# A change to a kernel

A Trainium2 kernel in Tile for eight cores. Each change is traced through the code before it is run; then its result is given, and at the end why.

## The inputs

From the reference program:

~~~python
kernel_name = 'mk_seq_postln_d1_jaxref_r8_1ee1c7'
~~~

The reference program's inputs, by name, type and shape, before any split over the cores:

~~~text
L0_attn_x: bfloat16 [16, 256, 128]
L0_attn_Wq: bfloat16 [128, 128]
L0_attn_Wk: bfloat16 [128, 128]
L0_attn_Wv: bfloat16 [128, 128]
L0_attn_Wo: bfloat16 [128, 128]
L0_attn_bo: bfloat16 [128]
L0_ffn_ln1_g: bfloat16 [128]
L0_ffn_ln1_b: bfloat16 [128]
L0_ffn_ln2_g: bfloat16 [128]
L0_ffn_ln2_b: bfloat16 [128]
L0_ffn_wq: bfloat16 [128, 128]
L0_ffn_bq: bfloat16 [128]
L0_ffn_wk: bfloat16 [128, 128]
L0_ffn_bk: bfloat16 [128]
L0_ffn_wv: bfloat16 [128, 128]
L0_ffn_bv: bfloat16 [128]
L0_ffn_wo: bfloat16 [128, 128]
L0_ffn_bo: bfloat16 [128]
L0_ffn_gate_w: bfloat16 [128, 8]
L0_ffn_gate_b: bfloat16 [8]
L0_ffn_w1: bfloat16 [8, 128, 512]
L0_ffn_b1: bfloat16 [8, 512]
L0_ffn_w2: bfloat16 [8, 512, 128]
L0_ffn_b2: bfloat16 [8, 128]
~~~

## The kernel

This version passes the check below.

~~~python
import contextlib
import numpy as np
from concourse import mybir
BF = mybir.dt.bfloat16
FH = mybir.dt.float16
F32 = mybir.dt.float32
ACTF = mybir.ActivationFunctionType
ALU = mybir.AluOpType
AX = mybir.AxisListType
P = 128
EPS = 1e-5
SCALE = 8.0 ** -0.5
SHIFT = -32.0
BIG = 1e30
def input_shard_spec():
    return {"L0_attn_x": (("core_a", "core_b", "hbm"), None, None)}
def kernel(tc, ins, outs):
    nc = tc.nc
    a = lambda n: ins["L0_attn_" + n]
    f = lambda n: ins["L0_ffn_" + n]
    out = outs[0]
    with contextlib.ExitStack() as st:
        const = st.enter_context(tc.sbuf_pool(name="const", bufs=1))
        work = st.enter_context(tc.sbuf_pool(name="work", bufs=2))
        ppool = st.enter_context(tc.sbuf_pool(name="ppool", bufs=12))
        midp = st.enter_context(tc.sbuf_pool(name="midp", bufs=4))
        psS = st.enter_context(tc.psum_pool(name="psS", bufs=3))
        psO = st.enter_context(tc.psum_pool(name="psO", bufs=2))
        psG = st.enter_context(tc.psum_pool(name="psG", bufs=3))
        ctab = np.zeros((P, 12), np.float32)
        for p in range(P):
            ctab[p, (p // 8) % 4] = 1.0
        ctab[:, 4:12] = 8.0 - np.arange(8)
        ctab_d = nc.inline_tensor(ctab)
        identb = const.tile([P, P], BF, name="identb")
        identh = const.tile([P, P], FH, name="identh")
        for t in (identb, identh):
            nc.gpsimd.memset(t[:], 0.0)
            nc.gpsimd.affine_select(
                out=t[:], in_=t[:], compare_op=ALU.not_equal, fill=1.0, base=0, pattern=[[-1, P]], channel_multiplier=1
            )
        MASK_PE = (0,1,2,3,4,5,6,7)
        maskneg = const.tile([P, P], BF, name="maskneg")
        nc.gpsimd.memset(maskneg[:], 0.0)
        nc.gpsimd.affine_select(
            out=maskneg[:],
            in_=maskneg[:],
            compare_op=ALU.is_ge,
            fill=-BIG,
            base=0,
            pattern=[[1, P]],
            channel_multiplier=-1,
        )
        wz = const.tile([P, 512], BF, name="wz")
        nc.vector.memset(wz[:].bitcast(F32), 0.0)
        KTq = []
        for b in range(2):
            t = const.tile([P, 4, 256], FH, name=f"KTq{b}")
            nc.vector.memset(t[:].rearrange("p j k -> p (j k)").bitcast(F32), 0.0)
            KTq.append(t)
        x_sb = const.tile([P, 4, P], BF, name="x_sb")
        xv = a("x").rearrange("b (c p) d -> p b c d", p=P)
        nc.sync.dma_start(out=x_sb[:, 0:2, :], in_=xv[:, 0])
        W = {}
        ct = const.tile([P, 12], F32, name="ct")
        for nm, eng in (("Wq", nc.sync), ("Wk", nc.scalar), (None, nc.sync), ("Wv", nc.scalar)):
            if nm is None:
                eng.dma_start(out=ct[:], in_=ctab_d[:, :])
                continue
            W[nm] = const.tile([P, P], BF, name="W_" + nm)
            eng.dma_start(out=W[nm][:], in_=a(nm)[:, :])
        hm, ew = ct[:, 0:4], ct[:, 4:12]
        nc.sync.dma_start(out=x_sb[:, 2:4, :], in_=xv[:, 1])
        W["Wo"] = const.tile([P, P], BF, name="W_Wo")
        nc.sync.dma_start(out=W["Wo"][:], in_=a("Wo")[:, :])
        def row_bc(src, n, name, eng):
            t = const.tile([P, n], BF, name=name)
            eng.dma_start(out=t[:], in_=src.rearrange("(o n) -> o n", o=1).broadcast_to([P, n]))
            return t
        bo_bc = row_bc(a("bo"), P, "bo_bc", nc.sync)
        col = {}
        def ld_col(nm):
            col[nm] = const.tile([P, 1], BF, name="c_" + nm)
            nc.sync.dma_start(out=col[nm][:], in_=f(nm).rearrange("(p o) -> p o", o=1))
        ld_col("ln1_g")
        ld_col("ln1_b")
        for nm in ("wk", "wq", "wv", "wo"):
            W[nm] = const.tile([P, P], BF, name="W_" + nm)
            nc.sync.dma_start(out=W[nm][:], in_=f(nm)[:, :])
            if nm == "wk":
                ld_col("bk")
            if nm == "wq":
                ld_col("bq")
        bv_bc = row_bc(f("bv"), P, "bv_bc", nc.sync)
        bof_bc = row_bc(f("bo"), P, "bof_bc", nc.sync)
        ld_col("ln2_g")
        ld_col("ln2_b")
        gb_bc = row_bc(f("gate_b"), 8, "gb_bc", nc.sync)
        gw = const.tile([P, 8], BF, name="gw")
        nc.sync.dma_start(out=gw[:], in_=f("gate_w")[:, :])
        w1 = const.tile([P, 8, 512], BF, name="w1")
        w2 = const.tile([P, 8, 4, P], BF, name="w2")
        b2 = const.tile([8, P], BF, name="b2")
        V = {}
        for L in range(2):
            for b in range(2):
                V[L, b] = const.tile([P, 2, 16, 9], FH, name=f"V{L}{b}")
                nc.gpsimd.memset(V[L, b][:, :, :, 8:9], 1.0)
        ones = const.tile([P, P], BF, name="ones")
        nc.gpsimd.memset(ones[:], 1.0 / P)
        mhalf = const.tile([P, 4], F32, name="mhalf")
        nc.gpsimd.memset(mhalf[:], -0.5)
        nc.sync.dma_start(out=b2[:], in_=f("b2")[:, :])
        b1r = const.tile([32, P], BF, name="b1r")
        nc.sync.dma_start(out=b1r[:], in_=f("b1").rearrange("e (c f) -> (e c) f", f=P))
        for q in range(4):
            nc.sync.dma_start(out=w1[:, 2 * q : 2 * q + 2], in_=f("w1")[2 * q : 2 * q + 2].rearrange("e h f -> h e f"))
            nc.sync.dma_start(
                out=w2[:, 2 * q : 2 * q + 2], in_=f("w2")[2 * q : 2 * q + 2].rearrange("e (c f) h -> f e c h", f=P)
            )
        ohp = []
        for u in range(4):
            t = const.tile([P, P], BF, name=f"ohp{u}")
            nc.gpsimd.memset(t[:], 0.0)
            ohp.append(t)
        def mm(o, l, r, start=True, stop=True):
            nc.tensor.matmul(o, l, r, start=start, stop=stop, skip_group_check=True)
        def transposed(src, ident, dt, n):
            ps = psG.tile([P, n, P], dt, name="tp", tag="G")
            for t in range(n):
                nc.tensor.transpose(ps[:, t, :], src[:, t, :], ident[:])
            return ps[:].rearrange("p t q -> p (t q)")
        quad = [slice(32 * j, 32 * j + 32) for j in range(4)]
        QK = {}
        def qkv0(b, hT):
            QT = work.tile([P, 256], FH, name="QT", tag="QT")
            QTm = work.tile([P, 4, 256], FH, name="QTm", tag="QTm")
            pq = psG.tile([P, 256], F32, name="q", tag="G")
            mm(pq[:], W["Wq"][:], hT[:])
            pk = psG.tile([P, 256], F32, name="k", tag="G")
            mm(pk[:], W["Wk"][:], hT[:])
            nc.vector.tensor_copy(QT[:], pq[:])
            if b == 0:
                for j in range(4):
                    nc.scalar.activation(KTq[b][quad[j], j], pk[quad[j]], ACTF.Copy)
                for i in range(4):
                    nc.vector.tensor_scalar(QTm[:, i], QT[:], hm[:, i : i + 1], None, ALU.mult)
            else:
                KT = work.tile([P, 256], FH, name="KT", tag="KT")
                nc.vector.tensor_copy(KT[:], pk[:])
                nc.vector.tensor_copy(KTq[b][quad[0], 0], KT[quad[0]])
                for i in range(4):
                    nc.vector.tensor_scalar(QTm[:, i], QT[:], hm[:, i : i + 1], None, ALU.mult)
                for j in range(1, 4):
                    nc.vector.tensor_copy(KTq[b][quad[j], j], KT[quad[j]])
            QK[0, b] = (QTm, KTq[b])
            yield
            pv = psG.tile([P, 2, P], F32, name="vps", tag="G")
            for t in range(2):
                mm(pv[:, t], hT[:, t * P : (t + 1) * P], W["Wv"][:])
            nc.vector.tensor_copy(V[0, b][:, :, :, 0:8], pv[:].rearrange("p t (h d) -> p t h d", d=8))
            yield
        def qkv1(b, t, hT):
            if t == 0:
                QK[1, b] = (work.tile([P, 4, 256], FH, name="QTm1", tag="QTm1"), KTq[b])
            QTm = QK[1, b][0]
            ts = slice(t * P, (t + 1) * P)
            pqk = psG.tile([P, 2, P], F32, name="qk", tag="G")
            mm(pqk[:, 1], W["wk"][:], hT[:, ts])
            mm(pqk[:, 0], W["wq"][:], hT[:, ts])
            KT = work.tile([P, P], FH, name="KT1", tag="KT1")
            nc.vector.tensor_scalar(KT[:], pqk[:, 1], col["bk"][:], None, ALU.add)
            QT = work.tile([P, P], FH, name="QT1", tag="QT1")
            nc.vector.tensor_scalar(QT[:], pqk[:, 0], col["bq"][:], None, ALU.add)
            nc.vector.tensor_copy(KTq[b][quad[0], 0, ts], KT[quad[0]])
            for j in range(1, 4):
                nc.gpsimd.tensor_copy(KTq[b][quad[j], j, ts], KT[quad[j]])
            for i in range(4):
                nc.vector.tensor_scalar(QTm[:, i, ts], QT[:], hm[:, i : i + 1], None, ALU.mult)
            yield
            pv = psG.tile([P, P], F32, name="vps", tag="G")
            mm(pv[:], ones[:], bv_bc[:], stop=False)
            mm(pv[:], hT[:, ts], W["wv"][:], start=False)
            o_ap = V[1, b][:, t, :, 0:8]
            src = pv[:].rearrange("p (h d) -> p h d", d=8)
            if b == 0:
                nc.scalar.activation(o_ap, src, ACTF.Copy)
            else:
                nc.vector.tensor_copy(o_ap, src)
            yield
        recs = const.tile([P, 8, 16], F32, name="recs")
        nrec = [0]
        def normalize(O, nq):
            n0 = nrec[0]
            nrec[0] = (n0 + nq) % 8
            rec = recs[:, n0 : n0 + nq]
            nc.vector.reciprocal(rec, O[:, :, :, 8])
            ctx = work.tile([P, nq, P], FH, name="ctx", tag="ctx")
            for t in range(nq):
                nc.vector.tensor_tensor(
                    ctx[:, t].rearrange("p (h d) -> p h d", d=8),
                    O[:, t, :, 0:8],
                    rec[:, t].unsqueeze(2).broadcast_to([P, 16, 8]),
                    ALU.mult,
                )
            return ctx
        def proj_out(ret, ctx, n, wo, res, bias):
            ps = psG.tile([P, n, P], F32, name="po", tag="G")
            for t in range(n):
                mm(ps[:, t], *res(t), start=(t == 0), stop=False)
                mm(ps[:, t], ones[:], bias[:], start=False, stop=False)
            ctxT = work.tile([P, n * P], FH, name="ctxT", tag="ctxT")
            nc.vector.tensor_copy(ctxT[:], transposed(ctx, identh, FH, n))
            yield
            for t in range(n):
                mm(ps[:, t], ctxT[:, t * P : (t + 1) * P], wo[:], start=False)
            ret.append(ps)
            yield
        def ln_stats(y, n):
            mv = work.tile([P, n, 2], F32, name="mv", tag="mv")
            for t in range(n):
                bn = work.tile([P, 6], F32, name="bn", tag="bn")
                nc.vector.bn_stats(bn[:], y[:, t])
                nc.vector.bn_aggr(mv[:, t], bn[:])
            return mv
        def exps(S, **kw):
            Pt = ppool.tile([P, 4, P], BF, name="Pt", tag="Pt")
            nc.scalar.activation(Pt[:].rearrange("p c q -> p (c q)"), S[:], ACTF.Exp, scale=SCALE, **kw)
            return Pt
        def causal(v, pat):
            nc.gpsimd.affine_select(
                out=v, in_=v, compare_op=ALU.is_ge, fill=0.0, base=0, pattern=pat + [[1, P]], channel_multiplier=-1
            )
        OO, PP = {}, {}
        def S_step(s, part=None):
            L, v = divmod(s, 8) if s < 8 else (1, s - 8)
            u, j = divmod(v, 4)
            b = u if L == 0 else u // 2
            qt = u % 2
            QTm, Kq = QK[L, b]
            tiles = PP.setdefault(s, {})
            if L == 0:
                src = [(kt, q) for kt, q in ((0, 0), (0, 1), (1, 1))]
            else:
                src = [(kt, qt) for kt in range(2)]
            for n, (kt, q) in enumerate(src):
                if part is not None and n != part:
                    continue
                S = psS.tile([P, 512], F32, name="S", tag="S")
                on_pe = L == 0 and kt == q and s in MASK_PE
                if on_pe:
                    mm(S[:], identb[:], maskneg[:].unsqueeze(1).broadcast_to([P, 4, P]), stop=False)
                mm(S[:], Kq[:, j, kt * P : (kt + 1) * P], QTm[:, :, q * P : (q + 1) * P], start=not on_pe)
                if L == 0:
                    Pt = exps(S)
                    if kt == q and not on_pe:
                        causal(Pt[:], [[0, 4]])
                else:
                    Pt = exps(S, bias=SHIFT)
                tiles[n] = Pt
        def warm(rhs=None):
            rhs = wz[:] if rhs is None else rhs
            t = psS.tile([P, 512], F32, name="warm", tag="S")
            n = rhs.shape[-1]
            mm(t[:, 0:n], rhs[:, 0:P], rhs)
        def PV_step(s, part=None):
            L, v = divmod(s, 8) if s < 8 else (1, s - 8)
            u, j = divmod(v, 4)
            b = u if L == 0 else u // 2
            Vt = V[L, b]
            T = PP[s]
            for t in range(2) if L == 0 else range(1):
                if part is not None and t != part:
                    continue
                key = (0, u, t) if L == 0 else (1, u)
                if j == 0:
                    OO[key] = psO.tile([P, 1, 16, 9], F32, name="O", tag="O")
                O = OO[key]
                for i in range(4):
                    h = 4 * j + i
                    if L == 0 and t == 0:
                        mm(O[:, 0, h], T[0][:, i], Vt[:, 0, h])
                    else:
                        lo, hi = (1, 2) if L == 0 else (0, 1)
                        mm(O[:, 0, h], T[lo][:, i], Vt[:, 0, h], stop=False)
                        mm(O[:, 0, h], T[hi][:, i], Vt[:, 1, h], start=False)
        live = {}
        x1s, lows = [None] * 2, {}
        def stage_a(b):
            xT = work.tile([P, 256], BF, name="xT", tag="xT")
            live["x"] = xT[:]
            nc.vector.tensor_copy(xT[:], transposed(x_sb[:, 2 * b : 2 * b + 2], identb, BF, 2))
            yield
            yield from qkv0(b, xT)
        def stage_c(b, t):
            ctx = normalize(OO[0, b, t], 1)
            ret = []
            yield from proj_out(ret, ctx, 1, W["Wo"], lambda _: (identb[:], x_sb[:, 2 * b + t]), bo_bc)
            ps = ret[0]
            if t == 0:
                lows[b] = (
                    work.tile([P, 2, 2], F32, name="mvc", tag="mvc"),
                    work.tile([P, 2], F32, name="q", tag="q"),
                    work.tile([P, 2], F32, name="r", tag="r"),
                    work.tile([P, 2, P], FH, name="xh", tag="xh"),
                    work.tile([P, 256], FH, name="hT", tag="hT"),
                )
            mv, q, r, xh, hT = lows[b]
            bn = work.tile([P, 6], F32, name="bn", tag="bn")
            nc.vector.bn_stats(bn[:], ps[:, 0])
            nc.vector.bn_aggr(mv[:, t], bn[:])
            nc.vector.tensor_scalar(q[:, t : t + 1], mv[:, t, 1:2], 1.0 + EPS, EPS * EPS, ALU.mult, ALU.add)
            nc.gpsimd.tensor_tensor(r[:, t : t + 1], q[:, t : t + 1], mhalf[:, 0:1], ALU.pow)
            nc.vector.tensor_scalar(xh[:, t], ps[:, 0], mv[:, t, 0:1], r[:, t : t + 1], ALU.subtract, ALU.mult)
            ts = slice(t * P, (t + 1) * P)
            nc.vector.tensor_scalar(
                hT[:, ts],
                transposed(xh[:, t : t + 1], identh, FH, 1),
                col["ln1_g"][:],
                col["ln1_b"][:],
                ALU.mult,
                ALU.add,
            )
            live["xh"], live["hT"] = xh[:, t], hT[:, ts]
            yield
            yield from qkv1(b, t, hT)
        def stage_c2(b):
            mv, q, r, xh, _ = lows[b]
            r0 = work.tile([P, 2], F32, name="r0", tag="r0")
            nc.vector.tensor_scalar(r0[:], mv[:, :, 1], EPS, None, ALU.add)
            nc.gpsimd.tensor_tensor(r0[:], r0[:], mhalf[:, 0:2], ALU.pow)
            nc.gpsimd.tensor_tensor(r[:], r[:], q[:], ALU.mult)
            nc.gpsimd.tensor_tensor(r0[:], r0[:], r[:], ALU.mult)
            x1 = const.tile([P, 2, P], FH, name=f"x1_{b}")
            for t in range(2):
                (nc.vector if b == 0 else nc.gpsimd).tensor_scalar(x1[:, t], xh[:, t], r0[:, t : t + 1], None, ALU.mult)
            x1s[b] = x1
        def rstd(mv):
            r = work.tile([P, 1], F32, name="r2", tag="r2")
            nc.vector.tensor_scalar(r[:], mv[:, 0, 1:2], EPS, None, ALU.add)
            nc.gpsimd.tensor_tensor(r[:], r[:], mhalf[:, 0:1], ALU.pow)
            return r
        G = {}
        def stage_e(u):
            b, qt = u // 2, u % 2
            ctx = normalize(OO[1, u], 1)
            ret = []
            yield from proj_out(ret, ctx, 1, W["wo"], lambda t: (identh[:], x1s[b][:, qt]), bof_bc)
            ps = ret[0]
            mv = ln_stats(ps, 1)
            r = rstd(mv)
            xh = work.tile([P, 1, P], FH, name="xh2", tag="xh2")
            nc.vector.tensor_scalar(xh[:, 0], ps[:, 0], mv[:, 0, 0:1], r[:], ALU.subtract, ALU.mult)
            x12 = const.tile([P, P], FH, name=f"x12{u}")
            nc.vector.tensor_tensor(x12[:], ps[:, 0], x1s[b][:, qt], ALU.add)
            hT = const.tile([P, P], FH, name=f"h2T{u}")
            nc.vector.tensor_scalar(
                hT[:], transposed(xh, identh, FH, 1), col["ln2_g"][:], col["ln2_b"][:], ALU.mult, ALU.add
            )
            ohT = const.tile([P, P], BF, name=f"ohT{u}")
            G[u] = (hT, ohp[u], ohT, x12)
            yield
            lg = psG.tile([P, 8], F32, name="lgp", tag="G")
            mm(lg[:], ones[:], gb_bc[:], stop=False)
            mm(lg[:], hT[:], gw[:], start=False)
            mx = work.tile([P, 1], F32, name="mx", tag="mx")
            nc.vector.tensor_reduce(out=mx[:], in_=lg[:], axis=AX.X, op=ALU.max)
            cand = work.tile([P, 8], F32, name="cand", tag="cand")
            nc.vector.scalar_tensor_tensor(cand[:], lg[:], mx[:], ew, ALU.is_ge, ALU.mult)
            mx2 = work.tile([P, 1], F32, name="mx2", tag="mx2")
            nc.vector.tensor_reduce(out=mx2[:], in_=cand[:], axis=AX.X, op=ALU.max)
            nc.vector.tensor_scalar(ohp[u][:, 0:8], cand[:], mx2[:], None, ALU.is_equal)
            yield
            nc.vector.tensor_copy(ohT[:], transposed(ohp[u][:].unsqueeze(1), identb, BF, 1))
            yield
        ON_DVE = {0: (0, 2, 4, 6), 1: (0, 3, 6), 2: (0, 3, 6), 3: (0, 3, 6)}
        b1T = const.tile([P, 8, 4], F32, name="b1T")
        nb1 = const.tile([P, 8, 4], BF, name="nb1")
        b1b = const.tile([P, 8, 4], BF, name="b1b")
        cst = {}
        cstT = {}
        for k in (0, 1):
            cst[k] = const.tile([P, P], FH, name=f"cst{k}")
            nc.gpsimd.memset(cst[k][:], 0.0)
            cstT[k] = const.tile([P, 8], FH, name=f"cstT{k}")
            nc.gpsimd.memset(cstT[k][:], 0.0)
        def b1_consts():
            ps = psG.tile([P, 32], BF, name="b1ps", tag="G")
            nc.tensor.transpose(ps[:], b1r[:], identb[0:32, 0:32])
            nc.vector.tensor_copy(b1T[:].rearrange("p e c -> p (e c)"), ps[:])
            nc.gpsimd.tensor_copy(b1b[:], b1T[:])
            nc.gpsimd.tensor_scalar(nb1[:], b1T[:], -1.0, None, ALU.mult)
        def moe_consts():
            pc = psG.tile([P, 8], F32, name="pc", tag="G")
            for e in range(8):
                for fc in range(4):
                    mm(pc[:, e : e + 1], w2[:, e, fc], b1b[:, e, fc : fc + 1], start=(e + fc == 0), stop=(fc == 3))
            nc.vector.tensor_copy(cstT[0][:, 0:7:2], pc[:, 0:7:2])
            nc.vector.tensor_copy(cstT[1][:, 0:7:3], pc[:, 0:7:3])
            yield
            for k in (0, 1):
                pt = psG.tile([8, P], FH, name="pt", tag="G")
                nc.tensor.transpose(pt[:], cstT[k][:], identh[:])
                nc.vector.tensor_tensor(cst[k][0:8], pt[:], b2[:], ALU.add)
            yield
        yms = {}
        mids, Ys = {}, {}
        def Z_step(k):
            u, e = divmod(k, 8)
            hT = G[u][0]
            z = psS.tile([P, 512], F32, name="z", tag="S")[:].rearrange("p (c t) -> p c t", c=4)
            for fc in range(4):
                mm(z[:, fc], w1[:, e, fc * P : (fc + 1) * P], hT[:], start=(fc == 0))
            mid = midp.tile([P, 4, P], BF, name="mid", tag="mid")
            if e in ON_DVE[u]:
                nc.vector.tensor_tensor(mid[:], z, nb1[:, e].unsqueeze(2).broadcast_to([P, 4, P]), ALU.max)
            else:
                for fc in range(4):
                    nc.scalar.activation(mid[:, fc], z[:, fc], ACTF.Relu, bias=b1T[:, e, fc : fc + 1])
            mids[k] = mid
        def D_step(k):
            u, e = divmod(k, 8)
            if e == 0:
                yms[u] = work.tile([P, 8, P], FH, name="ym", tag="ym")
            if e % 4 == 0:
                Ys[u] = psO.tile([P, 4, P], F32, name="Y", tag="O")
            Y, mid = Ys[u], mids.pop(k)
            for fc in range(4):
                mm(Y[:, e % 4], mid[:, fc], w2[:, e, fc], start=(e % 4 == 0 and fc == 0), stop=(fc == 3))
            if e % 4 == 3:
                g = e // 4
                oh = G[u][1]
                nc.vector.tensor_tensor(
                    yms[u][:, 4 * g : 4 * g + 4], Y[:], oh[:, 4 * g : 4 * g + 4].unsqueeze(2).broadcast_to([P, 4, P]), ALU.mult
                )
        def moe_out(u, hT, oh, ohT, x12, o):
            ym = yms[u]
            fin = psG.tile([P, P], F32, name="fin", tag="G")
            mm(fin[:], identh[:], x12[:], stop=False)
            mm(fin[:], ohT[:], cst[0 if u == 0 else 1][:], start=False, stop=False)
            for e in range(8):
                mm(fin[:], identh[:], ym[:, e], start=False, stop=(e == 7))
            mv = ln_stats(fin[:].unsqueeze(1), 1)
            r = rstd(mv)
            nc.vector.tensor_scalar(o, fin[:], mv[:, 0, 0:1], r[:], ALU.subtract, ALU.mult)
        o_tiles = []
        for u in range(4):
            o_tiles.append(const.tile([P, 1, P + 2 if u == 1 else P], BF, name=f"o_{u}"))
        okc = o_tiles[1][:, 0, P : P + 1]
        nc.gpsimd.memset(o_tiles[1][:, 0, P:], 1.0)
        def safe_check():
            clip = work.tile([P, P], F32, name="clip", tag="clip")
            rv = recs[:].rearrange("p t h -> p (t h)")
            nc.gpsimd.tensor_scalar(clip[:], rv, 1.0 / BIG, BIG, ALU.max, ALU.min)
            ok = work.tile([P, P], BF, name="ok", tag="ok")
            nc.vector.tensor_tensor(ok[:], clip[:], rv, ALU.is_equal)
            nc.vector.tensor_reduce(out=okc, in_=ok[:], axis=AX.X, op=ALU.min)
        gens = {"a0": stage_a(0), "a1": stage_a(1), **{f"c{b}{t}": stage_c(b, t) for b in range(2) for t in range(2)}}
        for u in range(4):
            gens[f"e{u}"] = stage_e(u)
        gens["mc"] = moe_consts()
        def run(prog):
            for tok in prog.split():
                if tok in gens:
                    next(gens[tok])
                elif tok[0] == "S":
                    n = tok[1:].rstrip("abc")
                    for part in tok[1 + len(n) :] or [None]:
                        S_step(int(n), part and "abc".index(part))
                elif tok[0] == "W":
                    n, _, k = tok[1:].partition(".")
                    for _ in range(int(n)):
                        warm(live[k] if k else None)
                elif tok[0] == "P":
                    n = tok[1:].rstrip("ab")
                    PV_step(int(n), "ab".index(tok[-1]) if len(n) < len(tok) - 1 else None)
                elif tok[0] == "Z":
                    Z_step(int(tok[1:]))
                elif tok[0] == "D":
                    D_step(int(tok[1:]))
                elif tok[0] == "f":
                    u = int(tok[1:])
                    moe_out(u, *G[u], o_tiles[u][:, 0, 0:P])
                elif tok == "x0" or tok == "x1":
                    stage_c2(int(tok[1]))
                elif tok == "ck":
                    safe_check()
                elif tok == "b1c":
                    b1_consts()
                elif tok == "c32":
                    for nm in ("bk", "bq"):
                        t = const.tile([P, 1], F32, name="c32_" + nm)
                        nc.gpsimd.tensor_copy(t[:], col[nm][:])
                        col[nm + "32"] = t
                else:
                    raise ValueError(tok)
        with tc.manual_schedule(engines={mybir.EngineType.PE}):
            run("W4 a0 a0 W2.x S0a S1a a0 a1 S2a P0a S3a P1a a1")
        run("c32 S0b S0c P2a S1b S1c P3a S2b P0b c00 S2c a1 S3b P1b S3c c00 P2b S4a S4b P3b c00 c01 S4c S5a c00 S5b c01 S5c c00 P4a S6a P4b c01")
        run("S6b P5a S6c P5b c01 S7a P6a S7b P6b c01 S7c S8a S9a P7a S10a P7b S11a")
        run("c10 S8b c10 S9b c11 P8 S10b c10 P9 c11 S11b c10 P10 c11 S12 P11 c10 c11 S13 P12 c11 b1c x0")
        run("S14 P13 e0 e0 S15 P14 S16 x1 P15 e0 e0 S17 P16 e1 e1 e0")
        run("S18 P17 Z0 S19 Z1 D0 P18 e1 e1 S20 Z2 D1 P19 e2 e2 e1 S21 Z3 D2 P20 mc mc S22 Z4 D3 P21")
        run("S23 Z5 D4 P22 e2 e2 P23 Z6 D5 e3 e3 e2 Z7 D6 Z8 D7 Z9 D8 Z10 D9 e3 e3 Z11 D10 Z12 D11 e3 Z13 D12")
        run("Z14 D13 Z15 D14 Z16 D15 f0 Z17 ck D16 Z18 D17 f1")
        run("Z19 D18 Z20 D19 Z21 D20 Z22 D21 Z23 D22 Z24 D23 Z25 D24 Z26 D25 f2")
        run("Z27 D26 Z28 D27 Z29 D28 Z30 D29 Z31 D30 D31 f3")
        def exact_attention(L, b):
            QTm, Kq = QK[L, b]
            Vt = V[L, b]
            Os = []
            for qt in range(2):
                O = psO.tile([P, 1, 16, 9], F32, name="Ox", tag="O")
                Os.append(O)
                for h in range(16):
                    j, i = divmod(h, 4)
                    S = psS.tile([P, 512], F32, name="S", tag="S")
                    mm(S[:, 0:256], QTm[:, i, qt * P : (qt + 1) * P], Kq[:, j, :])
                    sb = work.tile([P, 256], F32, name="sb", tag="sb")
                    nc.vector.tensor_copy(sb[:], S[:, 0:256])
                    if L == 0:
                        nc.gpsimd.affine_select(
                            out=sb[:],
                            in_=sb[:],
                            compare_op=ALU.is_ge,
                            fill=-BIG,
                            base=qt * P,
                            pattern=[[-1, 256]],
                            channel_multiplier=1,
                        )
                    m = work.tile([P, 1], F32, name="rm", tag="rm")
                    nc.vector.tensor_reduce(out=m[:], in_=sb[:], axis=AX.X, op=ALU.max)
                    nb = work.tile([P, 1], F32, name="nb", tag="nb")
                    nc.vector.tensor_scalar(nb[:], m[:], -SCALE, None, ALU.mult)
                    pe = work.tile([P, 2, P], BF, name="pe", tag="pe")
                    nc.scalar.activation(
                        pe[:].rearrange("p c k -> p (c k)"), sb[:], ACTF.Exp, scale=SCALE, bias=nb[:]
                    )
                    pT = work.tile([P, 256], BF, name="pT", tag="pT")
                    nc.vector.tensor_copy(pT[:], transposed(pe, identb, BF, 2))
                    o = O[:, 0, h]
                    mm(o, pT[:, 0:P], Vt[:, 0, h], stop=False)
                    mm(o, pT[:, P : 2 * P], Vt[:, 1, h], start=False)
            return Os
        ov = out.rearrange("(r b) (c p) d -> b c p r d", b=2, p=P)
        def gather(tiles, nm):
            ev = [const.tile([P, 8, t.shape[-1]], BF, name=f"{nm}{u}") for u, t in enumerate(tiles)]
            with tc.collective(replica_groups=[list(range(8))], shared_outs=[e[:] for e in ev], sems=4) as cc:
                for u in range(4):
                    cc.remote_dma_broadcast_einops(
                        ev[u][:], tiles[u][:, 0], remote_sem=cc.sems[u], repeat="R p f -> S p R f"
                    )
                for u in range(4):
                    cc.wait_inc(cc.sems[u], 16, acquire=[ev[u][:]])
            for u in range(4):
                nc.sync.dma_start(out=ov[u // 2, u % 2], in_=ev[u][:, :, 0:P])
            return ev
        ev = gather(o_tiles, "ev")
        pf = psG.tile([1, 8], F32, name="pf", tag="G")
        mm(pf[:], ones[:, 0:1], ev[1][:, :, P])
        mn = work.tile([1, 1], F32, name="mn", tag="mn")
        nc.vector.tensor_reduce(out=mn[:], in_=pf[:], axis=AX.X, op=ALU.min)
        flag = work.tile([1, 1], mybir.dt.int32, name="flag", tag="flag")
        nc.vector.tensor_scalar(flag[:], mn[:], 1.0, None, ALU.not_equal)
        unsafe = nc.values_load(flag[:], min_val=0, max_val=1)
        with tc.If(unsafe > 0, preferred_fallthrough_block=False):
            xo = [const.tile([P, 1, P], BF, name=f"xo_{u}") for u in range(4)]
            for b in range(2):
                for _ in stage_a(b):
                    pass
                Os = exact_attention(0, b)
                for t in range(2):
                    OO[0, b, t] = Os[t]
                    for _ in stage_c(b, t):
                        pass
                stage_c2(b)
                Os = exact_attention(1, b)
                for qt in range(2):
                    OO[1, 2 * b + qt] = Os[qt]
                    for _ in stage_e(2 * b + qt):
                        pass
            for u in range(4):
                for k in range(8 * u, 8 * u + 8):
                    Z_step(k)
                    D_step(k)
                moe_out(u, *G[u], xo[u][:, 0])
            gather(xo, "xev")
~~~

## The check

Each version is built for the chip and then run in the instruction-level simulator with its race detector on. The run must end, and the outputs must be finite and agree with the reference within bounds. A version can fail by a data race, a semaphore race, a deadlock, NaN or inf, wrong values, a read of memory that it has not written, or a refusal by the build. The simulator fills memory that was never written with NaN and refuses most reads of bytes that still belong to an earlier tile. Tile gives a tile its slot at its first write; tiles of one tag take their slots in the order in which the code first writes them, while other ready work may be reordered; a deadlock over slots is found when the kernel is built.

## Change 1, to the kernel above

~~~diff
--- before.py
+++ after.py
@@ -497,11 +497,10 @@
         with tc.manual_schedule(engines={mybir.EngineType.PE}):
             run("W4 a0 a0 W2.x S0a S1a a0 a1 S2a P0a S3a P1a a1")
         run("c32 S0b S0c P2a S1b S1c P3a S2b P0b c00 S2c a1 S3b P1b S3c c00 P2b S4a S4b P3b c00 c01 S4c S5a c00 S5b c01 S5c c00 P4a S6a P4b c01")
-        run("S6b P5a S6c P5b c01 S7a P6a S7b P6b c01 S7c S8a S9a P7a S10a P7b S11a")
-        run("c10 S8b c10 S9b c11 P8 S10b c10 P9 c11 S11b c10 P10 c11 S12 P11 c10 c11 S13 P12 c11 b1c x0")
-        run("S14 P13 e0 e0 S15 P14 S16 x1 P15 e0 e0 S17 P16 e1 e1 e0")
-        run("S18 P17 Z0 S19 Z1 D0 P18 e1 e1 S20 Z2 D1 P19 e2 e2 e1 S21 Z3 D2 P20 mc mc S22 Z4 D3 P21")
-        run("S23 Z5 D4 P22 e2 e2 P23 Z6 D5 e3 e3 e2 Z7 D6 Z8 D7 Z9 D8 Z10 D9 e3 e3 Z11 D10 Z12 D11 e3 Z13 D12")
+        run("S6b P5a S6c P5b c01 S7a P6a S7b P6b c01 S7c S8a P7a S9a P7b c10 S10a c11 S11a")
+        run("c10 S8b c11 S9b c10 P8 S10b c11 P9 c10 S11b c11 P10 c10 x0 S12 c11 P11 e0 S13 e0 P12 b1c S14 P13 e0 S15 P14 x1 e0 S16 P15 e0")
+        run("S17 e1 P16 e1 e1 Z0 S18 e1 P17 e1 Z1 D0 S19")
+        run("P18 Z2 D1 S20 Z3 D2 P19 e2 S21 e2 Z4 D3 P20 S22 Z5 D4 mc mc P21 S23 e2 e2 Z6 D5 P22 e2 Z7 D6 P23 Z8 D7 e3 e3 Z9 D8 e3 e3 Z10 D9 e3 Z11 D10 Z12 D11 Z13 D12")
         run("Z14 D13 Z15 D14 Z16 D15 f0 Z17 ck D16 Z18 D17 f1")
         run("Z19 D18 Z20 D19 Z21 D20 Z22 D21 Z23 D22 Z24 D23 Z25 D24 Z26 D25 f2")
         run("Z27 D26 Z28 D27 Z29 D28 Z30 D29 Z31 D30 D31 f3")
~~~

### Trace

1. Inventory, one hunk: five `run(...)` strings become five others; no function, shape or engine changes.
 - Line 1: `P7` and `S8a`–`S11a` are reordered; first trips of `c10` and `c11` move in.
 - Line 2: `c10`/`c11` now alternate; `x0`, `e0`, `b1c`, `x1` move. Tags G, O, Pt, ctx and ctxT are touched.
 - Line 3: `e1`, `Z0`, `Z1` and `D0` are re-spaced against `S17`–`S19`.
 - Lines 4–5: `e2`, `mc`, `e3` and Z/D up to `Z13 D12` are re-spaced; tags O, S, mid and G.

2. Does any generator run out? `stage_c` yields 2 in `proj_out`, 1, then 2 in `qkv1`: 5. New `c10`: 1+4; `c11`: 1+4. `stage_e` yields 5; `e0`, `e1`, `e2` and `e3` each appear five times. `mc` appears twice for two yields. No `next` overruns.

3. Are steps lost? S8–S11 have an a and a b part, then S12–S23 once each; P8–P23 once; Z0–Z13 and D0–D12 once, and the following line starts `Z14 D13`. Every S precedes its P: `S8b` before `P8`, `S11b` before `P11`, `S19` before `P18`, `S23` before `P22 P23`.

4. Readers before writers by name? `c10` first calls `normalize(OO[0, b, t], 1)`, after `P7a`; `c11` after `P7b`. `lows[1]` is made at c10's third trip, ahead of c11's third. `QK[1, 1]` is made at c10's fourth, ahead of c11's fourth; both precede `S16`. V[1,1] is filled by the fifth trips, before `P16`. `x0` stands before the first `e0`, which needs `x1s[0]`; `x1` before `e2`. `b1c` precedes `mc` and `Z0`. `G[0]` comes at e0's third trip, before `Z0`, and `G[1]` before `Z8`. These names all exist in time.

5. KTq[1] is rewritten by `qkv1(1, t)`. Its layer-0 readers S4–S7 end with `S7c`, issued earlier, so the dependency tracking sees the write after the reads. S8–S15 read KTq[0], completed by the earlier fourth `c01`.

6. Tag G, 3 banks, with PE order fixed by hand. Now c11's first trip precedes c10's second. First writes: po10, tp10, po11, tp11. Could tp11 starve? po10 cannot be freed before c10's second and third trips, which follow on PE. But tp10 is freed by `nc.vector.tensor_copy(ctxT[:], ...)`, which needs only PE work already issued. Slots come from a free pool, so tp11 takes tp10's bank. At c10's third trip, po10 and po11 are held and tp11 has been freed, leaving one bank for the xh transpose; po10 needs no later PE work to be released. A strict rotation would have put tp11 on po10's bank and closed a cycle, but allocation is by free slot.

7. Work tags with two slots: ctxT10 and ctxT11 are both live; the next ctxT is e0's, after both second trips have read theirs. ctx is consumed by its own transpose. KT1 and QT1 hold one per trip, read before the next reuse matters. mvc, q, r, xh and hT hold b=0 and b=1 only.

8. Tag O, 2 banks. `P8` needs OO[0,1,0] normalized (first `c10`), `P12` OO[0,1,1] (first `c11`), `P16` OO[1,0] (first `e0`). `D0` opens Y in OO[1,1]'s bank, released by the first `e1`, which precedes it. `P20` comes after both the first `e2` and `D3`, so a bank is free. `D4` takes the other; `D8` follows `D7`. No wait points forward in PE order.

9. Pt, 12 slots: the peak near `S9b` is 8a–11a, 8b, 9b, six. mid, 4 slots: Z runs one ahead of D, so two live. S tiles are drained by ScalarE or VectorE from earlier work.

10. G around `mc`: po2 is held after two `e2` trips; tp2 is already copied out, so pc and the two pt tiles use the remaining banks. po2's release at e2's third trip depends on PE work already issued.

11. has_written: the Trainium skill says a `first_mm` clears the whole bank × quadrants. The open groups po10 and po11 occupy separate banks, and each pool tile is padded to a bank, so alternating them clears nothing of the other. Y and O tiles that are live together also never share a bank.

12. `recs` columns: order remains c00, c01, c10, c11, e0–e3, so all eight are written before `ck`.

13. Weighing: no fault followed. The riskiest new access is tp11 written while po10 and po11 are both open; the `ctxT` copy that releases tp10 closes it. The forecast is a pass.

Verdict before the run: it passes the check (chance of passing: 89 in 100).

### Result

The version passed the check.

## Why change 1 passed

A near version read memory that it had not written, or went out of bounds:

~~~text
concourse.bass_interp.WorkerFailure: Worker process crashed during simulation: 1 (exit code 1), 2 (exit code 1), 3 (exit code 1), 4 (exit code 1), 5 (exit code 1), 6 (exit code 1), 7 (exit code 1), 8 (exit code 1)
Worker 1 raised RuntimeError: Attempt to read data for psum tensor O_897 (id: 93) accessed memory that's potentially conflicting with
- O_656 (line 277, id: 64)
(The other workers' errors are in this exception's `raised`, and on stderr.)
~~~

From that version to this one:

~~~diff
--- before.py
+++ after.py
@@ -501,5 +501,5 @@
         run("c10 S8b c11 S9b c10 P8 S10b c11 P9 c10 S11b c11 P10 c10 x0 S12 c11 P11 e0 S13 e0 P12 b1c S14 P13 e0 S15 P14 x1 e0 S16 P15 e0")
         run("S17 e1 P16 e1 e1 Z0 S18 e1 P17 e1 Z1 D0 S19")
-        run("P18 Z2 D1 S20 Z3 D2 e2 P19 S21 e2 Z4 D3 P20 S22 Z5 D4 mc mc P21 S23 e2 e2 Z6 D5 P22 e2 Z7 D6 P23 Z8 D7 e3 e3 Z9 D8 e3 e3 Z10 D9 e3 Z11 D10 Z12 D11 Z13 D12")
+        run("P18 Z2 D1 S20 Z3 D2 P19 e2 S21 e2 Z4 D3 P20 S22 Z5 D4 mc mc P21 S23 e2 e2 Z6 D5 P22 e2 Z7 D6 P23 Z8 D7 e3 e3 Z9 D8 e3 e3 Z10 D9 e3 Z11 D10 Z12 D11 Z13 D12")
         run("Z14 D13 Z15 D14 Z16 D15 f0 Z17 ck D16 Z18 D17 f1")
         run("Z19 D18 Z20 D19 Z21 D20 Z22 D21 Z23 D22 Z24 D23 Z25 D24 Z26 D25 f2")
~~~

The order that the near version broke is that between a layer-1 `P` step and the `stage_e` that consumes its tile. For `s >= 8`, `PV_step` sets `v` to `s - 8` and takes `u, j = divmod(v, 4)`, so P16–P19 fill `OO[1, 2]`, each writing four heads. The first `e2` calls `normalize(OO[1, u], 1)`, whose `nc.vector.reciprocal(rec, O[:, :, :, 8])` reads all 16 heads.

This version's string has `D2 P19 e2`, so heads 12–15 are written before that read is issued. The same holds elsewhere: P11 precedes the first `e0`, P15 the first `e1`, P23 the first `e3`.

The near version differs only in `e2 P19`. The read was then issued before P19's writes, so no dependency could make it wait for them. The columns of heads 12–15 still belonged to the bank's previous tile, which matches `O_897 ... potentially conflicting with - O_656`. Likely O_897 is `OO[1, 2]` and O_656 the earlier tenant `OO[1, 0]`, freed for P16; the message gives no unit numbers.

The deciding rule comes from code and message: a tile's reader must be issued after the last write that fills the bytes it reads, since the simulator refuses most reads of bytes of an earlier tile.

On a chip. No chip run of this version is shown, and a pass in the simulator leaves that open.

The trace in hindsight. The forecast was right. Two steps misstate the code, though the verdict does not fall with them. Step 1 says that five `run(...)` strings become five others; the hunk removes five and adds four, so there is no new fifth line. Step 6 says that PE order is fixed by hand, and step 8 leans on it; `with tc.manual_schedule(engines={mybir.EngineType.PE}):` encloses only the first `run` line, so the changed strings lie outside it, where first writes within a tag keep the code's order but other ready work may be reordered. The larger gap is in steps 3, 4 and 8: they checked S before P, `normalize` for `c10` and `c11`, and the release of O banks, but never that P11, P15, P19 and P23 precede the first `e0`, `e1`, `e2` and `e3`. That order is what the near version broke, while step 13 named `tp11` as the riskiest access. Recounted, step 2's five trips for each `c` and `e` generator, step 9's six Pt tiles and step 12's eight `recs` columns hold. The pass settles, for the build and the simulator, the doubt of step 6: po10 and po11 open together with tp11 did not deadlock.

To carry over. When a change re-interleaves a hand-written issue string, pair each consumer's first trip with the last step that writes its tile, not only with the step that opens or frees the slot; here, the fourth `P` of each unit before that unit's first `e`.
